# Sparse attention mix: the sum over candidate rows moves from the vector engine to identity matmuls accumulating in PSUM

A Trainium2 kernel in raw Bass, reviewed for correctness before it was run.

## The reference

~~~python
import numpy as np
import jax
import jax.numpy as jnp
def _softmax(x, axis=-1):
    return jax.nn.softmax(x, axis=axis)
def _gelu(x):
    return jax.nn.gelu(x, approximate=True)
def _silu(x):
    return jax.nn.silu(x)
def _sigmoid(x):
    return jax.nn.sigmoid(x)
def _layernorm(x, axis=-1, eps=1e-05):
    m = jnp.mean(x, axis=axis, keepdims=True)
    v = jnp.var(x, axis=axis, keepdims=True)
    return (x - m) / jnp.sqrt(v + eps)
def _scatter_add(tgt, idx, src, axis=0):
    return tgt.at[idx].add(src)
def _segment_sum(src, seg, n):
    return jax.ops.segment_sum(src, seg, n)
kernel_name = 'mk_adj_preln_d2_adj_r2_489404'
def setup_inputs(seed: int=0):
    np.random.seed(seed)
    _w = jnp.asarray
    def _rec_inputs():
        import jax
        import jax.numpy as jnp
        _gk = jax.random.key(seed)
        x = -0.0002928 + 1 * jax.random.normal(jax.random.fold_in(_gk, 1), (8192, 256), jnp.float32)
        _a = jax.random.bernoulli(jax.random.fold_in(_gk, 2), 0.000244141, (8192, 8192))
        adj = _a.astype(jnp.int32)
        return (x, adj)
    x, adj = _rec_inputs()
    def _L0_gnn_setup():
        import jax, jax.numpy as jnp
        import numpy as np
        N = 4096
        D_IN = 256
        D_OUT = 256
        key = jax.random.key(seed)
        k1, k2, k3, k4 = jax.random.split(key, 4)
        node_feats = jax.random.normal(k1, (N, D_IN), dtype=jnp.float32)
        adj_matrix = jax.random.randint(k2, (N, N), 0, 2, dtype=jnp.int32)
        w_self = jax.random.normal(k3, (D_OUT, D_IN), dtype=jnp.float32) * D_IN ** (-0.5)
        w_neigh = jax.random.normal(k4, (D_OUT, D_IN), dtype=jnp.float32) * D_IN ** (-0.5)
        return {'node_feats': node_feats, 'adj_matrix': adj_matrix, 'w_self': w_self, 'w_neigh': w_neigh}
    _L0_gnn_all = _L0_gnn_setup()
    _L0_gnn_in = {k: v for k, v in _L0_gnn_all.items() if k in ('w_self', 'w_neigh')}
    del _L0_gnn_all
    def _L1_gnn_setup():
        import jax, jax.numpy as jnp
        import numpy as np
        NEG_SLOPE = 0.2
        N, IN_DIM, OUT_DIM, N_HEADS = (2048, 256, 256, 4)
        D_K = OUT_DIM // N_HEADS
        key = jax.random.key(seed)
        k1, k2, k3, k4, k5 = jax.random.split(key, 5)
        H = jax.random.normal(k1, (N, IN_DIM), dtype=jnp.float32)
        A = jax.random.randint(k2, (N, N), 0, 2, dtype=jnp.int32)
        W = jax.random.normal(k3, (IN_DIM, OUT_DIM), dtype=jnp.float32) * (1.0 / np.sqrt(IN_DIM))
        a_l = jax.random.normal(k4, (N_HEADS, D_K), dtype=jnp.float32) * 0.1
        a_r = jax.random.normal(k5, (N_HEADS, D_K), dtype=jnp.float32) * 0.1
        return {'H': H, 'A': A, 'W': W, 'a_l': a_l, 'a_r': a_r}
    _L1_gnn_all = _L1_gnn_setup()
    _L1_gnn_in = {k: v for k, v in _L1_gnn_all.items() if k in ('W', 'a_l', 'a_r')}
    del _L1_gnn_all
    return {'x': x, 'adj': adj, 'L0_gnn_w_self': _L0_gnn_in['w_self'], 'L0_gnn_w_neigh': _L0_gnn_in['w_neigh'], 'L1_gnn_W': _L1_gnn_in['W'], 'L1_gnn_a_l': _L1_gnn_in['a_l'], 'L1_gnn_a_r': _L1_gnn_in['a_r']}
def reference(x, adj, L0_gnn_w_self, L0_gnn_w_neigh, L1_gnn_W, L1_gnn_a_l, L1_gnn_a_r):
    import jax
    import jax.numpy as jnp
    def _L0_gnn_ref(node_feats, adj_matrix, w_self, w_neigh):
        import jax, jax.numpy as jnp
        import numpy as np
        N = 4096
        D_IN = 256
        D_OUT = 256
        adj_f = adj_matrix.astype(node_feats.dtype)
        s = adj_f @ node_feats[:, 0]
        has_neigh = jnp.sum(adj_matrix, axis=1) > 0
        s = jnp.where(has_neigh, s, jnp.zeros_like(s))
        neigh_term = s[:, None] * jnp.sum(w_neigh, axis=1)[None, :]
        return jax.nn.relu(node_feats @ w_self.T + neigh_term)
    def _L1_gnn_ref(H, A, W, a_l, a_r):
        import jax, jax.numpy as jnp
        import numpy as np
        NEG_SLOPE = 0.2
        N, IN_DIM, OUT_DIM, N_HEADS = (2048, 256, 256, 4)
        D_K = OUT_DIM // N_HEADS
        n = H.shape[0]
        mask = A + jnp.eye(n, dtype=A.dtype) > 0
        Wh = (H @ W).reshape(n, N_HEADS, D_K)
        sl = jnp.einsum('nhd,hd->nh', Wh, a_l)
        sr = jnp.einsum('nhd,hd->nh', Wh, a_r)
        e = jax.nn.leaky_relu(sl[:, :, None] + sr.T[None, :, :], negative_slope=NEG_SLOPE)
        e = jnp.where(mask[:, None, :], e, -jnp.inf)
        alpha = jnp.nan_to_num(jax.nn.softmax(e, axis=2), nan=0.0)
        out = jnp.einsum('nhm,mhd->nhd', alpha, Wh).reshape(n, OUT_DIM)
        return jax.nn.elu(out)
    h = jnp.maximum(_layernorm(x, axis=-1), 0.0)
    x = x + _L0_gnn_ref(h, adj, L0_gnn_w_self, L0_gnn_w_neigh)
    h = jnp.maximum(_layernorm(x, axis=-1), 0.0)
    x = x + _L1_gnn_ref(h, adj, L1_gnn_W, L1_gnn_a_l, L1_gnn_a_r)
    return x
_drawn_inputs = setup_inputs
def setup_inputs(seed=0):
    import zlib
    import numpy as np
    out = dict(_drawn_inputs(seed))
    spreads = {}
    factors = {'L1_gnn_a_l': 32.675}
    for name, (base, spread) in spreads.items():
        noise = np.random.default_rng([zlib.crc32(name.encode()), seed]).standard_normal(out[name].shape)
        drawn = base * np.exp(spread * noise) if base else spread * noise
        out[name] = jnp.asarray(drawn.astype(out[name].dtype))
    for name, factor in factors.items():
        out[name] = (out[name] * factor).astype(out[name].dtype)
    return out
~~~

## The kernel before

This version passed the check below.

Parts that the change does not touch are left out, as marked.

~~~python
from contextlib import ExitStack
import concourse.bass as bass
from concourse import mybir
F32 = mybir.dt.float32
I32 = mybir.dt.int32
U32 = mybir.dt.uint32
ALU = mybir.AluOpType
ACT = mybir.ActivationFunctionType
AX = mybir.AxisListType
P = 128
EPS = 1e-5
SLOPE = 0.2
RING = 3
PEELED = 3
SENT = 8
SLOTS = 16
NEAR = 8
ALWAYS = 6
CAND = SLOTS + 1
ABSENT = 65536.0
FAR = 1e30
def preln_gnn_gat_kernel(nc, x, adj, w_self, w_neigh, w_gat, a_l, a_r, out):
    N, D = x.shape
    HEADS, DK = a_l.shape
    TILES = N // P
    HALF = N // 2
    DC = D // P
    ROW = D + 2 * HEADS
    SR, SL = D, D + HEADS
    XCH = 8
    ROUNDS = TILES // RING
    assert TILES == RING * ROUNDS + 1 and D == 2 * P and HEADS * DK == D
    SORT, UPD, SCORE, MIX = 4, 2, 4, 4
    KEY0 = HALF - 0.5
    OVF, SORTED = 7, 23
    KEYS = SORTED + SLOTS
    h0_dram = nc.dram_tensor("h0_table", [N, 1], F32, kind="Internal").ap()
    row_dram = nc.dram_tensor("row_table", [N, ROW], F32, kind="Internal").ap()
    x_tiles = x.rearrange("(t p) d -> p t d", p=P)
    with ExitStack() as ctx:
        def sb(name, shape, dt=F32):
            return ctx.enter_context(nc.sbuf_tensor(name, shape, dt))
        def ps(name):
            return ctx.enter_context(nc.psum_tensor(name, [P, 512], F32))
        def sem(name):
            return ctx.enter_context(nc.semaphore(name))
        def ring(name, shape, dt=F32):
            return [sb(f"{name}{i}", shape, dt) for i in range(RING)]
        big = sb("big", [P, 2 * RING * (HALF + SENT)], I32)
        A = [big[:, s * (HALF + SENT):(s + 1) * (HALF + SENT)] for s in range(2 * RING)]
        bigf = big[:].bitcast(F32)
        G = [bigf[:, i * CAND * ROW:(i + 1) * CAND * ROW].rearrange("p (j c) -> p j c", c=ROW) for i in range(RING)]
        at = (2 * RING - 1) * (HALF + SENT)
        w_raw, wn_raw, wneighT = (bigf[:, at + i * DC * D:at + (i + 1) * DC * D].rearrange("p (c d) -> p c d", c=DC)
                                  for i in range(3))
        al_b, ar_b, wa_tmp = (bigf[:, at + (3 * DC + i) * D:at + (3 * DC + i + 1) * D] for i in range(3))
        X = sb("x_rows", [P, TILES, D])
        keys_all = sb("keys_all", [P, TILES, SLOTS])
        stat0 = sb("stat0", [P, TILES, 6])
        mean0 = sb("mean0", [P, TILES])
        rstd0 = sb("rstd0", [P, TILES])
        nmr0 = sb("nmr0", [P, TILES])
        tmp0 = sb("tmp0", [P, TILES])
        h0c = sb("h0_columns", [P, TILES])
        h0r = sb("h0_rows", [TILES, P])
        ident = sb("ident", [P, P])
        ones = sb("ones", [P, P])
        eps = sb("eps", [P, 1])
# ... lines 69 to 141 left out
        def behind(k, r, lag):
            return k + (r - lag) // RING, (r - lag) % RING
        def later_round(k):
            return not isinstance(k, int) or k > 0
        def wait_alone(eng, sem, value):
# ... lines 147 to 149 left out
            eng.wait_ge(sem, value)
        def run(eng, *stages):
            def step(k, r):
                for stage, lag in stages:
# ... lines 154 to 161 left out
            for t in range(RING * ROUNDS, TILES + max(lag for _, lag in stages)):
                step(t // RING, t % RING)
        def x_tile(k, r):
            return X[:, bass.ds(num(k, r), 1), :].rearrange("p a d -> p (a d)")
        with nc.Block() as block:
# ... lines 167 to 184 left out
            def _(pool):
                nc.gpsimd.memset(ident[:], 0.0).then_inc(pool_consts, 1)
                nc.gpsimd.iota(rown[:], [[-P, TILES]], base=0, channel_multiplier=-1,
                               allow_small_or_imprecise_dtypes=True).then_inc(pool_consts, 1)
                nc.gpsimd.iota(mcol[:], [[1, P]], base=0, channel_multiplier=0,
                               allow_small_or_imprecise_dtypes=True).then_inc(pool_consts, 1)
                pool.wait_ge(pool_consts, 3)
                nc.gpsimd.affine_select(out=ident[:], in_=ident[:], compare_op=ALU.not_equal, fill=1.0,
# ... lines 193 to 197 left out
                def ask(r, j, signal):
                    nc.gpsimd.indirect_dma_start(
                        out=h0g[r][:, j:j + 1], out_offset=None, in_=h0_dram[:, :],
                        in_offset=bass.IndirectOffsetOnAxis(ap=nbr[r][:, j:j + 1], axis=0),
                        bounds_check=N - 1, oob_is_err=False).then_inc(signal, 16)
                def gather(k, r):
                    t = num(k, r)
                    wait_alone(pool, sort_step, (t + 1) * SORT)
                    if later_round(k):
                        wait_alone(pool, counted, t - RING + 1)
# ... lines 208 to 230 left out
            def _(dve):
# ... lines 232 to 238 left out
                for c in range(TILES // XCH):
                    dve.wait_ge(x_in[c], 16)
                    for t in range(c * XCH, (c + 1) * XCH):
                        last = nc.vector.bn_stats(stat0[:, t, :], X[:, t, :])
                last.then_inc(stat0_done, 1)
                dve.wait_ge(stat0_done, 1)
                def ln(ins, n):
# ... lines 246 to 257 left out
                ln(nc.vector.tensor_tensor(h0c[:], h0c[:], nmr0[:], ALU.add), 6)
                nc.vector.tensor_scalar(h0c[:], h0c[:], 0.0, None, ALU.max).then_inc(h0_done, 1)
                dve.wait_ge(w_in, 16 * 5)
                dve.wait_ge(consts, 1)
# ... lines 262 to 280 left out
                def sort(k, r):
                    t = num(k, r)
                    def step(ins, n):
                        ins.then_inc(sort_step, 1)
                        if n < SORT:
                            wait_alone(dve, sort_step, t * SORT + n)
                    if later_round(k):
                        wait_alone(dve, keys_kept, t - RING + 1)
# ... lines 289 to 295 left out
                def update(k, r):
                    t = num(k, r)
                    def step(ins, n):
                        ins.then_inc(upd_step, 1)
                        wait_alone(dve, upd_step, t * UPD + n)
                    wait_alone(dve, u_ready, t + 1)
                    step(nc.vector.scalar_tensor_tensor(x_tile(k, r), p_u[r][:, 0:D], 0.0, x_tile(k, r), ALU.max, ALU.add), 1)
# ... lines 303 to 315 left out
            def _(act):
# ... lines 317 to 321 left out
                for i, dst in enumerate((wselfT[:], wneighT)):
                    act.wait_ge(w_turned, i + 1)
                    nc.scalar.copy(dst.rearrange("p c d -> p (c d)"), p_u[i][:]).then_inc(w_copied, 1)
                act.wait_ge(vs_done, 1)
                nc.scalar.copy(vsum[:], p_u[2][:, 0:D]).then_inc(vs_copied, 1)
                act.wait_ge(ln0_step, 3)
                nc.scalar.activation(tmp0[:], tmp0[:], ACT.Sqrt, bias=eps[:], scale=1.0 / D).then_inc(sd0_done, 1)
# ... lines 329 to 332 left out
                def make_keys(k, r):
                    t = num(k, r)
                    act.wait_ge(searched, 2 * t + 2)
                    if later_round(k):
                        act.wait_ge(sort_step, (t - RING + 1) * SORT)
                        act.wait_ge(valid_ready, t - RING + 1)
                    nc.scalar.activation(near_half[r][:], found[r][:, 0:8], ACT.Copy, bias=KEY0, scale=-1.0
# ... lines 340 to 342 left out
                def list_neighbours(k, r):
                    t = num(k, r)
                    act.wait_ge(sort_step, (t + 1) * SORT)
                    if later_round(k):
                        act.wait_ge(h0_near[r], k * 16 * NEAR)
                        act.wait_ge(h0_far, t - RING + 1)
                    sorted_keys = keys[r][:, SORTED:KEYS]
                    nc.scalar.activation(nbr[r][:], sorted_keys, ACT.Copy, bias=KEY0, scale=-1.0).then_inc(nbr_ready, 1)
                    nc.scalar.copy(keys_all[:, bass.ds(t, 1), :].rearrange("p a j -> p (a j)"), sorted_keys
                                   ).then_inc(keys_kept, 1)
                def keep_counts(k, r):
# ... lines 354 to 359 left out
                    act.wait_ge(count_copied, 2 * t + 2)
                    nc.scalar.copy(degree_int[0:1, bass.ds(t, 1)], degree[0:1, bass.ds(t, 1)]).then_inc(degree_ready, 1)
                def first_norm(k, r):
                    t = num(k, r)
                    if later_round(k):
                        wait_alone(act, h_turned, t - RING + 1)
                    nc.scalar.activation(h[r][:], x_tile(k, r), ACT.Relu, bias=nmr0[:, bass.ds(t, 1)],
                                         scale=rstd0[:, bass.ds(t, 1)]).then_inc(h_ready, 1)
                    act.wait_ge(h_turned, t + 1)
                    if later_round(k):
                        act.wait_ge(u_ready, t - RING + 1)
                    nc.scalar.copy(hT[r][:], p_hT[:, 0:D]).then_inc(hT_ready, 1)
                def sum_neighbours(k, r):
# ... lines 373 to 376 left out
                    act.wait_ge(s_summed, t + 1)
                    nc.scalar.activation(sdiag[r][:], ident[:], ACT.Copy, scale=svec[r][:]).then_inc(sdiag_ready, 1)
                def deviation(k, r):
                    act.wait_ge(mv_ready, num(k, r) + 1)
# ... lines 381 to 392 left out
                def write_rows(k, r):
# ... lines 394 to 398 left out
                    act.wait_ge(row_copied, t + 1)
                    act.dma_start(row_dram[bass.ds(t * P, P), :], rows[r][:]).then_inc(row_out[r], 16)
                run(act, (list_neighbours, 1), (keep_counts, 1), (first_norm, 2), (deviation, 3), (second_norm, 4),
                    (write_rows, 4), (sum_neighbours, 2), (make_keys, 0))
# ... lines 403 to 405 left out
            def _(pe):
                pe.wait_ge(w_in, 16 * 5)
                pe.wait_ge(pool_consts, 5)
                for i, raw in enumerate((w_raw, wn_raw)):
                    for c in range(DC):
                        for o in range(DC):
                            at_col = c * D + o * P
                            last = nc.tensor.transpose(p_u[i][:, at_col:at_col + P], raw[:, o, c * P:(c + 1) * P], ident[:])
                    last.then_inc(w_turned, 1)
                pe.wait_ge(w_copied, 2)
                pe.wait_ge(consts, 1)
                for c in range(DC):
                    last = nc.tensor.matmul(p_u[2][:, 0:D], ones[:], wneighT[:, c, :], start=(c == 0), stop=(c == DC - 1))
                last.then_inc(vs_done, 1)
                pe.wait_ge(h0_done, 1)
                nc.tensor.transpose(p_cnt[0:TILES, 0:P], h0c[:], ident[:]).then_inc(h0_turned, 1)
                pe.wait_ge(h0_copied, 1)
                pe.wait_ge(vs_copied, 1)
                pe.wait_ge(wa_step, 4 * DC)
                def count(k, r):
                    t = num(k, r)
                    pe.wait_ge(valid_ready, t + 1)
                    if not (isinstance(t, int) and t == 0):
                        pe.wait_ge(degree_ready, t)
                    nc.tensor.matmul(p_cnt[:, 0:KEYS], ones[:], valid[r][:], start=True, stop=True).then_inc(counted, 1)
                def turn_first(k, r):
                    t = num(k, r)
# ... lines 433 to 435 left out
                    for c in range(DC):
                        last = nc.tensor.transpose(p_hT[:, c * P:(c + 1) * P], h[r][:, c * P:(c + 1) * P], ident[:])
                    last.then_inc(h_turned, 1)
                def first_product(k, r):
                    t = num(k, r)
                    pe.wait_ge(hT_ready, t + 1)
                    if later_round(k):
                        pe.wait_ge(upd_step, (t - RING) * UPD + 1)
                    for c in range(DC):
                        nc.tensor.matmul(p_u[r][:, 0:D], hT[r][:, c * P:(c + 1) * P], wselfT[:, c, :],
                                         start=(c == 0), stop=False)
                    pe.wait_ge(sdiag_ready, t + 1)
                    nc.tensor.matmul(p_u[r][:, 0:D], sdiag[r][:], vsum[:], start=False, stop=True).then_inc(u_ready, 1)
                def table_rows(k, r):
                    t = num(k, r)
# ... lines 451 to 453 left out
                    for c in range(DC):
                        last = nc.tensor.transpose(p_gT[:, c * P:(c + 1) * P], g[r][:, c * P:(c + 1) * P], ident[:])
                    last.then_inc(g_turned, 1)
                    pe.wait_ge(gT_ready, t + 1)
                    if not (isinstance(t, int) and t == 0):
                        pe.wait_ge(row_copied, t)
                    for c in range(DC):
                        last = nc.tensor.matmul(p_row[:, 0:ROW], gT[r][:, c * P:(c + 1) * P], wx[:, c, :],
                                                start=(c == 0), stop=(c == DC - 1))
                    last.then_inc(row_ready, 1)
                run(pe, (count, 1), (turn_first, 2), (table_rows, 4), (first_product, 2))
        tiles_listed, list_step = sem("tiles_listed"), sem("list_step")
# ... lines 466 to 469 left out
        D_STEPS = 7
# ... lines 471 to 481 left out
        with nc.Block() as block:
            @block.sync
            def _(sp):
                def load(i, t):
                    sp.wait_ge(d_free, i + 1)
                    sp.dma_start(x_at(t), x[bass.ds(t * P, P), :]).then_inc(d_in, 16)
                    for s in range(2):
                        sp.dma_start(A[s][:, 0:HALF], adj[bass.ds(t * P, P), s * HALF:(s + 1) * HALF]).then_inc(d_in, 16)
                        sp.dma_start(h0_all[s], h0_dram[s * HALF:(s + 1) * HALF, :].rearrange("n o -> o n")
                                     .broadcast_to([P, HALF])).then_inc(d_in, 16)
                each_dense_tile(sp, load)
            @block.vector
            def _(dve):
# ... lines 495 to 507 left out
                nc.vector.tensor_copy(dense_count[:], dense_sum[:])
                nc.vector.tensor_scalar(dense_tile[:], order[:], -1.0, 0.0, ALU.add, ALU.max).then_inc(tiles_listed, 1)
                dve.sem_inc(d_free, 1)
                def sums(i, t):
# ... lines 512 to 530 left out
            def _(act):
                def norms(i, t):
                    wait_alone(act, d_in, (i + 1) * 16 * 5)
                    nc.scalar.activation(h[0][:], x_at(t), ACT.Relu, bias=nmr0[:, bass.ds(t, 1)],
                                         scale=rstd0[:, bass.ds(t, 1)]).then_inc(d_h, 1)
                    act.wait_ge(d_hT, i + 1)
                    nc.scalar.copy(hT[0][:], p_hT[:, 0:D]).then_inc(d_hT_copied, 1)
# ... lines 538 to 545 left out
                    act.wait_ge(d_row_copied, i + 1)
                    act.dma_start(row_dram[bass.ds(t * P, P), :], rows[0][:]).then_inc(d_out, 16)
                    act.wait_ge(d_out, (i + 1) * 16)
                    act.sem_inc(d_free, 1)
                each_dense_tile(act, norms)
            @block.tensor
            def _(pe):
                def products(i, t):
                    pe.wait_ge(d_h, i + 1)
                    for c in range(DC):
                        last = nc.tensor.transpose(p_hT[:, c * P:(c + 1) * P], h[0][:, c * P:(c + 1) * P], ident[:])
                    last.then_inc(d_hT, 1)
                    pe.wait_ge(d_hT_copied, i + 1)
                    for c in range(DC):
                        last = nc.tensor.matmul(p_u[0][:, 0:D], hT[0][:, c * P:(c + 1) * P], wselfT[:, c, :],
                                                start=(c == 0), stop=(c == DC - 1))
                    last.then_inc(d_u, 1)
                    pe.wait_ge(d_g, i + 1)
                    for c in range(DC):
                        last = nc.tensor.transpose(p_gT[:, c * P:(c + 1) * P], g[0][:, c * P:(c + 1) * P], ident[:])
                    last.then_inc(d_gT, 1)
                    pe.wait_ge(d_gT_copied, i + 1)
                    for c in range(DC):
                        last = nc.tensor.matmul(p_row[:, 0:ROW], gT[0][:, c * P:(c + 1) * P], wx[:, c, :],
                                                start=(c == 0), stop=(c == DC - 1))
                    last.then_inc(d_row, 1)
                each_dense_tile(pe, products)
        tables_ready, table_step = sem("tables_ready"), sem("table_step")
        lists_ready, self_in = sem("lists_ready"), [sem(f"self_in{i}") for i in range(RING)]
        rows_in = [sem(f"rows_in{i}") for i in range(RING)]
        score_step, shifted, exp_done = sem("score_step"), sem("shifted"), sem("exp_done")
        mix_step, mixed, mixed_exp, low_ready = sem("mix_step"), sem("mixed"), sem("mixed_exp"), sem("low_ready")
        res_step, res_ready = sem("res_step"), sem("res_ready")
        res_out = [sem(f"res_out{i}") for i in range(RING)]
        lists, mixv, low, res = nbr, h, y, g
        at = RING * CAND * ROW
        penalty = bigf[:, at:at + TILES * CAND].rearrange("p (t j) -> p t j", j=CAND)
        gone = bigf[:, at + TILES * CAND:at + TILES * (CAND + SLOTS)].rearrange("p (t j) -> p t j", j=SLOTS)
        with nc.Block() as block:
            @block.sync
            def _(sp):
                def own_rows(k, r):
                    t = num(k, r)
                    if later_round(k):
                        sp.wait_ge(mixed, t - RING + 1)
                    sp.dma_start(G[r][:, 0, :], row_dram[bass.ds(t * P, P), :]).then_inc(self_in[r], 16)
                def write(k, r):
                    t = num(k, r)
                    sp.wait_ge(res_ready, t + 1)
                    sp.dma_start(out[bass.ds(t * P, P), :], res[r][:]).then_inc(res_out[r], 16)
                run(sp, (own_rows, 0), (write, 3))
                for r in range(RING):
                    sp.wait_ge(res_out[r], 16 * len(range(r, TILES, RING)))
            @block.gpsimd
            def _(pool):
                pool.wait_ge(tables_ready, 1)
                def ask(r, j, signal):
                    nc.gpsimd.indirect_dma_start(
                        out=G[r][:, j + 1, :], out_offset=None, in_=row_dram[:, :],
                        in_offset=bass.IndirectOffsetOnAxis(ap=lists[r][:, j:j + 1], axis=0),
                        bounds_check=N - 1, oob_is_err=False).then_inc(signal, 16)
                def gather(k, r):
                    t = num(k, r)
                    wait_alone(pool, lists_ready, t + 1)
                    if later_round(k):
                        wait_alone(pool, mixed, t - RING + 1)
                    for j in range(ALWAYS):
                        ask(r, j, rows_in[r])
                    due = pool.value_load(due_int[0:1, bass.ds(t, 1)], min_val=16 * ALWAYS, max_val=16 * SLOTS)
                    with pool.If(due > 16 * ALWAYS):
                        ask(r, ALWAYS, rows_in[r])
                        with pool.If(due > 16 * (ALWAYS + 1)):
                            ask(r, ALWAYS + 1, rows_in[r])
                            with pool.If(due > 16 * (ALWAYS + 2)):
                                ask(r, ALWAYS + 2, rows_in[r])
                                with pool.If(due > 16 * (ALWAYS + 3)):
                                    for j in range(ALWAYS + 3, SLOTS):
                                        ask(r, j, rows_in[r])
                run(pool, (gather, 0))
            @block.scalar
            def _(act):
                def list_rows(k, r):
                    t = num(k, r)
                    if later_round(k):
                        act.wait_ge(mixed, t - RING + 1)
                    nc.scalar.activation(lists[r][:], keys_all[:, bass.ds(t, 1), :].rearrange("p a j -> p (a j)"),
                                         ACT.Copy, bias=KEY0, scale=-1.0).then_inc(lists_ready, 1)
                def exps(k, r):
                    act.wait_ge(shifted, num(k, r) + 1)
                    nc.scalar.activation(pr[r][:], sc[r][:], ACT.Exp).then_inc(exp_done, 1)
                def elu_low(k, r):
                    t = num(k, r)
                    act.wait_ge(mixed, t + 1)
                    if later_round(k):
                        act.wait_ge(res_ready, t - RING + 1)
                    nc.scalar.activation(low[r][:], mixv[r][:], ACT.Exp).then_inc(mixed_exp, 1)
                    act.wait_ge(mixed_exp, t + 1)
                    nc.scalar.activation(low[r][:], low[r][:], ACT.Relu, bias=1.0, scale=-1.0).then_inc(low_ready, 1)
                run(act, (list_rows, 0), (elu_low, 2), (exps, 1))
            @block.vector
            def _(dve):
                def table(ins, n):
                    ins.then_inc(table_step, 1)
                    dve.wait_ge(table_step, n)
                nc.vector.tensor_scalar(due[:], degree[:], float(ALWAYS), 16.0, ALU.max, ALU.mult)
                table(nc.vector.tensor_scalar(due_all[:], degree[:], float(ALWAYS + 3), 16.0 * SLOTS,
                                              ALU.is_gt, ALU.mult), 1)
                nc.vector.tensor_tensor(due_int[:], due[:], due_all[:], ALU.max).then_inc(tables_ready, 1)
                nc.vector.memset(penalty[:, :, 0], 0.0)
                nc.vector.tensor_scalar(gone, keys_all[:], KEY0 + 0.5 - N, -FAR, ALU.is_lt, ALU.mult)
                table(nc.vector.tensor_tensor(penalty[:, :, 1:CAND], keys_all[:],
                                              rown[:].rearrange("p (t o) -> p t o", o=1).broadcast_to([P, TILES, SLOTS]),
                                              ALU.is_equal), 2)
                table(nc.vector.scalar_tensor_tensor(penalty[:, :, 1:CAND], penalty[:, :, 1:CAND], -FAR, gone,
                                                     ALU.mult, ALU.add), 3)
                due_of = [dve.alloc_register(f"due{i}") for i in range(RING)]
                due_total = [dve.alloc_register(f"due_total{i}") for i in range(RING)]
                for r in range(RING):
                    dve.reg_mov(due_total[r], 0)
                def heads(ap, n):
                    return ap.rearrange("p (o h) -> p o h", o=1).broadcast_to([P, n, HEADS])
                def after_score(k, r, n):
                    dve.wait_ge(score_step, num(k, r) * SCORE + n)
                def read_due(k, r):
                    t = num(k, r)
                    dve.reg_mov(due_of[r], dve.value_load(due_int[0:1, bass.ds(t, 1)], min_val=16 * ALWAYS, max_val=16 * SLOTS))
                    dve.reg_add(due_total[r], due_total[r], due_of[r])
                def score(k, r):
                    wait_alone(dve, self_in[r], (k + 1) * 16)
                    dve.wait_ge(rows_in[r], dve.snap(due_total[r]))
                    nc.vector.tensor_tensor(sc[r][:], G[r][:, :, SR:SR + HEADS], heads(G[r][:, 0, SL:SL + HEADS], CAND),
                                            ALU.add).then_inc(score_step, 1)
                def mask(k, r):
                    after_score(k, r, 1)
                    out_of_it = penalty[:, bass.ds(num(k, r), 1), :].rearrange("p a (j o) -> p (a j) o", o=1
                                                                              ).broadcast_to([P, CAND, HEADS])
                    nc.vector.tensor_tensor(sc[r][:], sc[r][:], out_of_it, ALU.add).then_inc(score_step, 1)
                def leaky(k, r):
                    after_score(k, r, 2)
                    nc.vector.scalar_tensor_tensor(sc2[r][:], sc[r][:], SLOPE, sc[r][:], ALU.mult, ALU.max
                                                   ).then_inc(score_step, 1)
                def highest(k, r):
                    after_score(k, r, 3)
                    nc.vector.tensor_reduce(mx[r][:], sc2[r][:].rearrange("p j h -> p h j"), AX.X, ALU.max
                                            ).then_inc(score_step, 1)
                def shift(k, r):
                    after_score(k, r, 4)
                    nc.vector.tensor_tensor(sc[r][:], sc2[r][:], heads(mx[r][:], CAND), ALU.subtract).then_inc(shifted, 1)
                def after_mix(k, r, n):
                    dve.wait_ge(mix_step, num(k, r) * MIX + n)
                def sum_exps(k, r):
                    dve.wait_ge(exp_done, num(k, r) + 1)
                    nc.vector.tensor_reduce(den[r][:], pr[r][:].rearrange("p j h -> p h j"), AX.X, ALU.add
                                            ).then_inc(mix_step, 1)
                def invert(k, r):
                    after_mix(k, r, 1)
                    nc.vector.reciprocal(rden[r][:], den[r][:]).then_inc(mix_step, 1)
                def weights(k, r):
                    after_mix(k, r, 2)
                    nc.vector.tensor_tensor(pr[r][:], pr[r][:], heads(rden[r][:], CAND), ALU.mult).then_inc(mix_step, 1)
                def mix(k, r):
                    def weigh(n):
                        after_mix(k, r, 3)
                        w = pr[r][:, 0:n, :].rearrange("p j (h o) -> p j h o", o=1).broadcast_to([P, n, HEADS, DK])
                        wh = G[r][:, 0:n, 0:D]
                        nc.vector.tensor_tensor(wh.rearrange("p j (h k) -> p j h k", h=HEADS),
                                                wh.rearrange("p j (h k) -> p j h k", h=HEADS), w, ALU.mult
                                                ).then_inc(mix_step, 1)
                        after_mix(k, r, 4)
                        nc.vector.tensor_reduce(mixv[r][:], wh.rearrange("p j d -> p d j"), AX.X, ALU.add
                                                ).then_inc(mixed, 1)
                    filled = dve.snap(due_of[r])
                    with dve.If(filled > 16 * (ALWAYS + 1)):
                        with dve.If(filled > 16 * (ALWAYS + 2)):
                            weigh(CAND)
                        with dve.Else():
                            weigh(ALWAYS + 3)
                    with dve.Else():
                        with dve.If(filled > 16 * ALWAYS):
                            weigh(ALWAYS + 2)
                        with dve.Else():
                            weigh(ALWAYS + 1)
                def add_high(k, r):
                    if later_round(k):
                        dve.wait_ge(res_out[r], k * 16)
                    dve.wait_ge(mixed, num(k, r) + 1)
                    nc.vector.scalar_tensor_tensor(res[r][:], mixv[r][:], 0.0, x_tile(k, r), ALU.max, ALU.add
                                                   ).then_inc(res_step, 1)
                def add_low(k, r):
                    t = num(k, r)
                    dve.wait_ge(res_step, t + 1)
                    dve.wait_ge(low_ready, t + 1)
                    nc.vector.tensor_tensor(res[r][:], res[r][:], low[r][:], ALU.subtract).then_inc(res_ready, 1)
                run(dve, (read_due, 0), (score, 0), (add_high, 1), (mask, 0), (leaky, 0), (highest, 0), (shift, 0),
                    (add_low, 1), (sum_exps, 0), (invert, 0), (weights, 0), (mix, 0))
        e_free, e_in, e_block_in, e_block_free = sem("e_free"), sem("e_in"), sem("e_block_in"), sem("e_block_free")
        e_diag, e_spread, e_args, e_exps, e_turned, e_copied, e_product = (
            sem(f"e_{n}") for n in ("diag", "spread", "args", "exps", "turned", "copied", "product"))
        e_step, e_tile_step, e_low, e_low_exp, e_res, e_out = (
            sem(f"e_{n}") for n in ("step", "tile_step", "low", "low_exp", "res", "out"))
        BLOCKS = HALF // P
        E_STEPS, E_TILE_STEPS = 12, 7
        off = [2 * (HALF + SENT)]
        def take(width):
            off[0] += width
            return bigf[:, off[0] - width:off[0]]
        e_self, e_rows, e_mask, e_neg = take(ROW), take(ROW), take(P), take(P)
        e_dg, e_raw, e_sc, e_p, e_pT = (take(HEADS * P) for _ in range(5))
        e_rel, e_mx, e_bm, e_new, e_dc, e_corr, e_sum, e_l = (take(HEADS) for _ in range(8))
        e_acc, e_lowv = take(D), take(D)
        def per_head(ap):
            return ap.rearrange("p (h m) -> p h m", h=HEADS)
        def over_columns(ap, n):
            return ap.rearrange("p (h o) -> p h o", o=1).broadcast_to([P, HEADS, n])
        def every_head(ap):
            return ap.rearrange("p (o m) -> p o m", o=1).broadcast_to([P, HEADS, P])
        def each_block(eng, i, body):
            for s in range(2):
                with eng.Fori(0, BLOCKS) as b:
                    body((i * 2 + s) * BLOCKS + b, s, b)
        with nc.Block() as block:
            @block.sync
            def _(sp):
                def load(i, t):
                    sp.wait_ge(e_free, i + 1)
                    for s in range(2):
                        sp.dma_start(A[s][:, 0:HALF], adj[bass.ds(t * P, P), s * HALF:(s + 1) * HALF]).then_inc(e_in, 16)
                    sp.dma_start(e_self, row_dram[bass.ds(t * P, P), :]).then_inc(e_in, 16)
                    def block_rows(n, s, b):
                        sp.wait_ge(e_block_free, n + 1)
                        sp.dma_start(e_rows, row_dram[bass.ds(b * P + s * HALF, P), :]).then_inc(e_block_in, 16)
                    each_block(sp, i, block_rows)
                    sp.wait_ge(e_res, i + 1)
                    sp.dma_start(out[bass.ds(t * P, P), :], res[0][:]).then_inc(e_out, 16)
                    sp.wait_ge(e_out, (i + 1) * 16)
                    sp.sem_inc(e_free, 1)
                each_dense_tile(sp, load)
            @block.vector
            def _(dve):
                dve.sem_inc(e_free, 1)
                dve.sem_inc(e_block_free, 1)
                def attend(i, t):
# ... lines 788 to 796 left out
                    def one_block(n, s, b):
# ... lines 798 to 822 left out
                        wait_alone(dve, e_product, n + 1)
                        nc.vector.tensor_tensor(e_acc, e_acc, p_u[2][:, 0:D], ALU.add).then_inc(e_block_free, 1)
                        wait_alone(dve, e_block_free, n + 2)
                        dve.sem_inc(e_step, 1)
# ... lines 827 to 837 left out
            def _(act):
                def exps(i, t):
                    def one_block(n, s, b):
                        act.wait_ge(e_args, n + 1)
                        nc.scalar.activation(e_corr, e_dc, ACT.Exp)
                        nc.scalar.activation(e_p, e_sc, ACT.Exp).then_inc(e_exps, 1)
                        act.wait_ge(e_turned, n + 1)
                        nc.scalar.copy(e_pT, p_u[1][:]).then_inc(e_copied, 1)
                    each_block(act, i, one_block)
                    act.wait_ge(e_low, i + 1)
                    nc.scalar.activation(e_lowv, e_lowv, ACT.Exp).then_inc(e_low_exp, 1)
                each_dense_tile(act, exps)
            @block.tensor
            def _(pe):
                def products(i, t):
                    def one_block(n, s, b):
                        pe.wait_ge(e_diag, n + 1)
                        nc.tensor.matmul(p_u[0][:], ones[:], e_dg, start=True, stop=True).then_inc(e_spread, 1)
                        pe.wait_ge(e_exps, n + 1)
                        for q in range(HEADS):
                            last = nc.tensor.transpose(p_u[1][:, q * P:(q + 1) * P], e_p[:, q * P:(q + 1) * P], ident[:])
                        last.then_inc(e_turned, 1)
                        pe.wait_ge(e_copied, n + 1)
                        for q in range(HEADS):
                            last = nc.tensor.matmul(p_u[2][:, q * DK:(q + 1) * DK], e_pT[:, q * P:(q + 1) * P],
                                                    e_rows[:, q * DK:(q + 1) * DK], start=True, stop=True)
                        last.then_inc(e_product, 1)
                    each_block(pe, i, one_block)
                each_dense_tile(pe, products)
_INS = ["x", "adj", "L0_gnn_w_self", "L0_gnn_w_neigh", "L1_gnn_W", "L1_gnn_a_l", "L1_gnn_a_r"]
def kernel(**inputs):
# ... lines 869 to 874 left out
    for name in _INS:
        a = _np.ascontiguousarray(inputs[name])
        arrays[f"in_{name}_dram"] = a
        args.append(nc.dram_tensor(f"in_{name}_dram", a.shape, _mybir.dt.from_np(a.dtype), kind="ExternalInput").ap())
    args.append(nc.dram_tensor("out_0_dram", inputs["x"].shape, _mybir.dt.float32, kind="ExternalOutput").ap())
# ... lines 880 to 883 left out
~~~

## The change

The vector engine used to weight each tile's gathered rows and then reduce them over candidates, which was its longest stage. This version leaves only the weighting there. The tensor engine adds the weighted rows into `p_u[r]` through identity matmuls, taking only as many rows as the tile's `due_int` asks for. ELU and the residual then read the sum straight from PSUM, and the stage lags shift so that each engine has other work while the matmuls run.

~~~diff
--- before.py
+++ after.py
@@ -29,9 +29,9 @@
     SR, SL = D, D + HEADS
     XCH = 8
     ROUNDS = TILES // RING
     assert TILES == RING * ROUNDS + 1 and D == 2 * P and HEADS * DK == D
-    SORT, UPD, SCORE, MIX = 4, 2, 4, 4
+    SORT, UPD, SCORE, MIX = 4, 2, 4, 3
     KEY0 = HALF - 0.5
     OVF, SORTED = 7, 23
     KEYS = SORTED + SLOTS
     h0_dram = nc.dram_tensor("h0_table", [N, 1], F32, kind="Internal").ap()
@@ -573,12 +573,12 @@
         tables_ready, table_step = sem("tables_ready"), sem("table_step")
         lists_ready, self_in = sem("lists_ready"), [sem(f"self_in{i}") for i in range(RING)]
         rows_in = [sem(f"rows_in{i}") for i in range(RING)]
         score_step, shifted, exp_done = sem("score_step"), sem("shifted"), sem("exp_done")
-        mix_step, mixed, mixed_exp, low_ready = sem("mix_step"), sem("mixed"), sem("mixed_exp"), sem("low_ready")
+        mix_step, weighed, mixed, mixed_exp, low_ready = sem("mix_step"), sem("weighed"), sem("mixed"), sem("mixed_exp"), sem("low_ready")
         res_step, res_ready = sem("res_step"), sem("res_ready")
         res_out = [sem(f"res_out{i}") for i in range(RING)]
-        lists, mixv, low, res = nbr, h, y, g
+        lists, low, res = nbr, y, g
         at = RING * CAND * ROW
         penalty = bigf[:, at:at + TILES * CAND].rearrange("p (t j) -> p t j", j=CAND)
         gone = bigf[:, at + TILES * CAND:at + TILES * (CAND + SLOTS)].rearrange("p (t j) -> p t j", j=SLOTS)
         with nc.Block() as block:
@@ -637,12 +637,12 @@
                     t = num(k, r)
                     act.wait_ge(mixed, t + 1)
                     if later_round(k):
                         act.wait_ge(res_ready, t - RING + 1)
-                    nc.scalar.activation(low[r][:], mixv[r][:], ACT.Exp).then_inc(mixed_exp, 1)
+                    nc.scalar.activation(low[r][:], p_u[r][:, 0:D], ACT.Exp).then_inc(mixed_exp, 1)
                     act.wait_ge(mixed_exp, t + 1)
                     nc.scalar.activation(low[r][:], low[r][:], ACT.Relu, bias=1.0, scale=-1.0).then_inc(low_ready, 1)
-                run(act, (list_rows, 0), (elu_low, 2), (exps, 1))
+                run(act, (list_rows, 0), (elu_low, 3), (exps, 1))
             @block.vector
             def _(dve):
                 def table(ins, n):
                     ins.then_inc(table_step, 1)
@@ -702,43 +702,61 @@
                     nc.vector.reciprocal(rden[r][:], den[r][:]).then_inc(mix_step, 1)
                 def weights(k, r):
                     after_mix(k, r, 2)
                     nc.vector.tensor_tensor(pr[r][:], pr[r][:], heads(rden[r][:], CAND), ALU.mult).then_inc(mix_step, 1)
-                def mix(k, r):
-                    def weigh(n):
+                def weigh(k, r):
+                    def weigh_rows(n):
                         after_mix(k, r, 3)
                         w = pr[r][:, 0:n, :].rearrange("p j (h o) -> p j h o", o=1).broadcast_to([P, n, HEADS, DK])
-                        wh = G[r][:, 0:n, 0:D]
-                        nc.vector.tensor_tensor(wh.rearrange("p j (h k) -> p j h k", h=HEADS),
-                                                wh.rearrange("p j (h k) -> p j h k", h=HEADS), w, ALU.mult
-                                                ).then_inc(mix_step, 1)
-                        after_mix(k, r, 4)
-                        nc.vector.tensor_reduce(mixv[r][:], wh.rearrange("p j d -> p d j"), AX.X, ALU.add
-                                                ).then_inc(mixed, 1)
+                        wh = G[r][:, 0:n, 0:D].rearrange("p j (h k) -> p j h k", h=HEADS)
+                        nc.vector.tensor_tensor(wh, wh, w, ALU.mult).then_inc(weighed, 1)
                     filled = dve.snap(due_of[r])
                     with dve.If(filled > 16 * (ALWAYS + 1)):
                         with dve.If(filled > 16 * (ALWAYS + 2)):
-                            weigh(CAND)
+                            weigh_rows(CAND)
                         with dve.Else():
-                            weigh(ALWAYS + 3)
+                            weigh_rows(ALWAYS + 3)
                     with dve.Else():
                         with dve.If(filled > 16 * ALWAYS):
-                            weigh(ALWAYS + 2)
+                            weigh_rows(ALWAYS + 2)
                         with dve.Else():
-                            weigh(ALWAYS + 1)
+                            weigh_rows(ALWAYS + 1)
                 def add_high(k, r):
                     if later_round(k):
                         dve.wait_ge(res_out[r], k * 16)
                     dve.wait_ge(mixed, num(k, r) + 1)
-                    nc.vector.scalar_tensor_tensor(res[r][:], mixv[r][:], 0.0, x_tile(k, r), ALU.max, ALU.add
+                    nc.vector.scalar_tensor_tensor(res[r][:], p_u[r][:, 0:D], 0.0, x_tile(k, r), ALU.max, ALU.add
                                                    ).then_inc(res_step, 1)
                 def add_low(k, r):
                     t = num(k, r)
                     dve.wait_ge(res_step, t + 1)
                     dve.wait_ge(low_ready, t + 1)
                     nc.vector.tensor_tensor(res[r][:], res[r][:], low[r][:], ALU.subtract).then_inc(res_ready, 1)
-                run(dve, (read_due, 0), (score, 0), (add_high, 1), (mask, 0), (leaky, 0), (highest, 0), (shift, 0),
-                    (add_low, 1), (sum_exps, 0), (invert, 0), (weights, 0), (mix, 0))
+                run(dve, (read_due, 0), (score, 0), (add_low, 2), (mask, 0), (leaky, 0), (highest, 0), (shift, 0),
+                    (add_high, 1), (sum_exps, 0), (invert, 0), (weights, 0), (weigh, 0))
+            @block.tensor
+            def _(pe):
+                def sum_rows(k, r):
+                    t = num(k, r)
+                    def add(j, start=False, stop=False):
+                        return nc.tensor.matmul(p_u[r][:, 0:D], ident[:], G[r][:, j, 0:D], start=start, stop=stop)
+                    filled = pe.value_load(due_int[0:1, bass.ds(t, 1)], min_val=16 * ALWAYS, max_val=16 * SLOTS)
+                    pe.wait_ge(weighed, t + 1)
+                    if later_round(k):
+                        pe.wait_ge(res_ready, t - RING + 1)
+                    add(0, start=True)
+                    with pe.If(filled > 16 * ALWAYS):
+                        add(ALWAYS + 1)
+                        with pe.If(filled > 16 * (ALWAYS + 1)):
+                            add(ALWAYS + 2)
+                            with pe.If(filled > 16 * (ALWAYS + 2)):
+                                for j in range(ALWAYS + 3, CAND):
+                                    add(j)
+                    for j in range(1, ALWAYS + 1):
+                        last = add(j, stop=(j == ALWAYS))
+                    last.then_inc(mixed, 1)
+                pe.wait_ge(tables_ready, 1)
+                run(pe, (sum_rows, 0))
         e_free, e_in, e_block_in, e_block_free = sem("e_free"), sem("e_in"), sem("e_block_in"), sem("e_block_free")
         e_diag, e_spread, e_args, e_exps, e_turned, e_copied, e_product = (
             sem(f"e_{n}") for n in ("diag", "spread", "args", "exps", "turned", "copied", "product"))
         e_step, e_tile_step, e_low, e_low_exp, e_res, e_out = (
~~~

## The check

The check is the build for the chip, then a run in the instruction-level simulator with its race detector on. The run must end, and the outputs must be finite and agree with the reference within bounds. The ways it can end:

A. it passes
B. a data race: two accesses to the same memory (SBUF, PSUM or DRAM) that nothing orders, a PSUM bank conflict among them
C. a semaphore race: a wait that different increments can meet, or an increment or clear that is not ordered with a wait and can change what the wait sees
D. deadlock or hang: instructions wait on each other for ever, whether the build finds the cycle, the simulator stops, or the run times out
E. NaN or inf turns up in an output or on the way
F. wrong values: finite, but they differ from the reference by more than the check allows
G. a read of memory that was never written or still holds another tile's data, or an access out of bounds
H. the build refuses the kernel: no space, an operand or instruction that the hardware rules do not allow, or a check of the builder such as low-precision accumulation
I. the chip stops the program with an error

## The review, before the run

**PSUM bank `p_u[r]`: the riskiest place.** The bank now has one writer and two readers.
- PE writes it in `sum_rows`.
- ACT reads it with `nc.scalar.activation(low[r][:], p_u[r][:, 0:D], ACT.Exp)`.
- DVE reads it with `scalar_tensor_tensor(res[r][:], p_u[r][:, 0:D], 0.0, x_tile(k, r), ...)`.

Writer against readers is ordered. Both readers wait for `mixed >= t+1`, which the last matmul raises. The rewrite three tiles later waits `pe.wait_ge(res_ready, t - RING + 1)`. `res_ready` comes from `add_low`, which waited on both `res_step` (DVE read done) and `low_ready` (ACT read done).

Reader against reader is not ordered. For tile u-2:
- `add_high(u-2)` runs in DVE step u-1, after `shift(u-1)`.
- `elu_low(u-2)` has lag 3 and runs in ACT step u+1, after `exps(u-1)` and `list_rows(u+1)`.
- `exps(u-1)` waits only for `shifted >= u`, raised by `shift(u-1)`, just before `add_high(u-2)`.
- `list_rows(u+1)` waits for `mixed >= u-1`, and so does `add_high(u-2)`.
- `elu_low(u-2)` also waits for `res_ready >= u-4`, which concerns tile u-5.

No wait on ACT covers `res_step`, and `add_high` does not wait for `mixed_exp`. When PE finishes late, the same `mixed` increment releases DVE into the bank and ACT into a 16-element copy followed by its own read of that bank.

Both reads cover 128 partitions and the same 256 columns. The Trainium skill's PSUM page counts two different engines reading one bank and quadrant together as a collision. Previously `mixv` was in SBUF, where two readers are harmless. Had `add_high` kept its place before `shift`, lag 3 would have ordered the pair through `exps`.

**G[r].** DVE weights in place and raises `weighed`; PE waits `weighed >= t+1`. The refill by SP and Pool waits for `mixed`, now raised by PE's last in-order read. Safe.

**Row sets.** `due_int` is 96, 112, 128, 144 or 256. DVE weights 7, 8, 9, 17 and 17 rows. PE adds 0..6, then 7 above 96, 8 above 112, and 9..16 above 128. The sets match. Ungathered rows at 144 were already scored and reduced before this change, so finiteness is unchanged.

**Counts.** `MIX` is 3: `sum_exps`, `invert` and `weights` raise 3t+1..3t+3, and the waits ask for exactly those. `weighed` and `mixed` each rise once per tile in every branch.

**Accumulation.** `add(0, start=True)` always runs first and `add(ALWAYS, stop=True)` last. The conditional adds lie between on the same engine and bank. Output is 256 fp32 columns in one bank.

**Deadlock.** `add_low(t-2)` in DVE step t needs `elu_low(t-2)` in ACT step t+1. That step first needs `mixed` of tile t-2 and, from step t, `exps(t-1)`. DVE supplied both inputs by step t-1. `add_high(t-1)` needs PE on t-1, which needs `weighed` of t-1 and `add_low(t-4)`, both earlier. Tail steps cover lag 3.

**Other buffers.** `low[r]` is rewritten after `res_ready` of t-3. `res[r]` waits for `res_out`. `pr[r]` is rewritten after `shift(t)`, which follows `add_high(t-3)` and hence `weighed` of t-3. `due_int` is read on PE after `tables_ready`.

**Build and numerics.** `value_load` and `If` on PE follow the Pool pattern. Rows of `big` bitcast to fp32 already serve as moving operands (`e_rows`). The identity sum changes the order of fp32 additions. `mixv` has no remaining use in the visible code.

Least trust: the unordered ACT and DVE reads of `p_u[r]`. The main doubt is whether the detector counts a read against a read in one bank.

A 0.36, B 0.53, C 0.02, D 0.03, E 0.01, F 0.02, G 0.01, H 0.02, I 0.00
Forecast: B.

## The result

The version failed with a data race.

~~~text
PsumBankConflict: PSUM bank conflict (core 0): Activation READ(p_u0) and the earlier DVE READ(p_u0) both use PSUM bank 0, partitions 0-31, and nothing orders them: the earlier instruction is DVE instruction #844 and engine Activation is only synchronized with DVE instructions through #843. Two engines may not access one 2048-byte PSUM bank within the same 32-partition quadrant at the same time, reads included and whether or not their bytes overlap (here partitions 0-127 on DVE and 0-127 on Activation): the bank is one single-ported RAM per partition and the hardware does not arbitrate. On trn2 the NEFF runs to completion and NRT reports TRAINIUM_NC_ERROR_TYPE_PSUM_COLLISION (NRT_EXEC_COMPLETED_WITH_ERR, code 1004), a colliding read can return corrupted data and a colliding Activation or DVE write is mostly dropped; measured for every pairing of a PE write, an Activation read or write and a DVE read or write in one block, clean across quadrants and across banks. Order the two with a semaphore wait, or put them on different banks. (neuron-cc's scheduler fences such pairs, in a pass concourse does not run; Tile serializes the accesses to each PSUM bank.)
Prior Instruction I-4659 : DVE TensorScalarPtr wait:S[mixed]>=1 out=[dt.float32@g0_set:[[256, 128], [1, 256]]] in=[dt.float32@p_u0_set:[[512, 128], [1, 256]], 0, dt.float32@x_rows_set:[[16384, 128], [1, 256]]] op0=AluOpType.max reverse0=False op1=AluOpType.add reverse1=False apply_transpose=False is_tensor_scalar_addr=False is_scalar_tensor_tensor=True is_tensor_tensor_scan=False negate_second_output=False  update:S[res_step]++1
Current Instruction I-4417 : ACT Activation wait:S[mixed]>=1 out=[dt.float32@low0_set:[[256, 128], [1, 256]]] in=[dt.float32@p_u0_set:[[512, 128], [1, 256]], 0, 1, 0] func=ActivationFunctionType.Exp  update:S[mixed_exp]++1
~~~

## The repair

A later version passed the same check. Against the failing version:

~~~diff
--- before.py
+++ after.py
@@ -629,19 +629,19 @@
                     if later_round(k):
                         act.wait_ge(mixed, t - RING + 1)
                     nc.scalar.activation(lists[r][:], keys_all[:, bass.ds(t, 1), :].rearrange("p a j -> p (a j)"),
                                          ACT.Copy, bias=KEY0, scale=-1.0).then_inc(lists_ready, 1)
                 def exps(k, r):
                     act.wait_ge(shifted, num(k, r) + 1)
                     nc.scalar.activation(pr[r][:], sc[r][:], ACT.Exp).then_inc(exp_done, 1)
                 def elu_low(k, r):
                     t = num(k, r)
-                    act.wait_ge(mixed, t + 1)
+                    act.wait_ge(res_step, t + 1)
                     if later_round(k):
                         act.wait_ge(res_ready, t - RING + 1)
                     nc.scalar.activation(low[r][:], p_u[r][:, 0:D], ACT.Exp).then_inc(mixed_exp, 1)
                     act.wait_ge(mixed_exp, t + 1)
                     nc.scalar.activation(low[r][:], low[r][:], ACT.Relu, bias=1.0, scale=-1.0).then_inc(low_ready, 1)
                 run(act, (list_rows, 0), (elu_low, 3), (exps, 1))
             @block.vector
             def _(dve):
                 def table(ins, n):
~~~

## Why

**The fault.** The sum over candidates now stays in PSUM, and two engines read it there. On DVE, `add_high` reads `p_u[r][:, 0:D]` with `scalar_tensor_tensor`. On ACT, `elu_low` reads the same columns with `nc.scalar.activation(low[r][:], p_u[r][:, 0:D], ACT.Exp)`. Before its read, the one wait each makes on this tile is `mixed >= t + 1`. That orders each reader after the PE write, but it does not order one reader against the other.

In the version before, both stages read `mixv`, an alias of `h` in SBUF. They were just as unordered there, but SBUF has no bank rule against two readers.

**How the message comes about.** Both printed instructions wait for `S[mixed]>=1`, and `mixed` rises once per tile, so the tile is 0 and `r` is 0.
- The DVE instruction writes `g0`, which is `res[0]`. It is `add_high` of tile 0.
- The ACT instruction has `func=ActivationFunctionType.Exp` and reads `p_u0`. It is `elu_low` of tile 0.

With lag 1, DVE reaches `add_high` of tile 0 in step 1, directly after `shift` of tile 1. With lag 3, ACT reaches `elu_low` of tile 0 in step 3. Before that read, ACT's latest wait on a DVE instruction of this pipeline is `act.wait_ge(shifted, num(k, r) + 1)` in `exps` of tile 1, run in step 2. In step 3, `list_rows` of tile 3 waits for `mixed >= 1`, which is raised by PE.

ACT therefore knows of DVE up to `shift` of tile 1, and the next DVE instruction is the bank read. That fits "only synchronized with DVE instructions through #843" against an earlier instruction `#844`. The message does not name #843; that it is `shift` of tile 1 is inferred from the stage order.

The order of stages contributes. This version moved `add_high` from before `mask` to after `shift`. In its old place, with `elu_low` at lag 3, the wait on `shifted` would have covered it for every tile but the last, after which no further `shift` comes (not run).

**The repair.** One line changes: `act.wait_ge(mixed, t + 1)` in `elu_low` becomes `act.wait_ge(res_step, t + 1)`. `add_high` carries `.then_inc(res_step, 1)` on the reading instruction itself, and the code shown raises `res_step` nowhere else, so `t + 1` means that DVE's read of tile `t` has completed. `add_high` had itself waited for `mixed >= t + 1`, so ACT is still ordered after PE's last matmul.

This is a cure, not a silencing: the two reads can no longer overlap. The repaired version passed.

**No cycle is added.** `add_high` of tile `t` stands in DVE step `t+1`, and `elu_low` of tile `t` stands later, in ACT step `t+3`. The latest ACT work that DVE waits for before that `add_high` is `low_ready` of tile `t-1`, raised in ACT step `t+2`, before that `elu_low`.

**What has nothing to do with it.** `MIX = 3`, the `weighed` semaphore, the order and flags of the identity matmuls, the branches on `filled` and `pe.wait_ge(res_ready, t - RING + 1)` are unchanged in the version that passed.

**Not settled.** The failing run stopped at this conflict, so it shows nothing of the values. The message proves that order was missing; it does not show that the two reads overlapped in time.

## On a chip

By the Trainium skill's PSUM page it would do harm whenever the two reads overlap: a ScalarE read against a VectorE read of one bank and quadrant was measured on trn2 to raise `PSUM_COLLISION` (status 1004), with mostly wrong data for the colliding readers. Both reads here cover 256 columns on all 128 partitions, and one `mixed` increment can release both engines when PE is late; how often they would overlap in this kernel was not run.

## The review in hindsight

The review named the fault and the letter. The deciding step was to set the readers of `p_u[r]` against each other after the writer had been cleared against both: "Reader against reader is not ordered." It then listed the latest waits ACT passes before `elu_low` and found that the last one on DVE ends at `shift`, one stage short of `add_high`. That fits the gap between #843 and #844 in the message.

It also saw why the same pair was harmless in SBUF, and that the old place of `add_high` would have been covered through `exps`. The second point, as the review put it, is too wide: for the last tile no later `shift` exists, so `exps` would not have covered that tile (not run).

The remaining hedge, "whether the detector counts a read against a read in one bank", was wider than it needed to be. The PSUM page it cited says that reads against reads collide, and the check lists a PSUM bank conflict among its data races. The checks of row sets, counts and buffer reuse are consistent with the repair, which changed none of those lines.

## What to carry to other kernels

When a buffer moves from SBUF to PSUM, list its readers again and order every pair of them on different engines, because two reads of one bank and quadrant at the same time collide just as a read and a write do. A shared wait on the producer orders neither reader against the other; let one wait on a semaphore that the other's read raises. When pipeline stages are also reordered, find the last instruction of the other engine that a wait covers and see whether the access falls before or after it, for the last tile as well as the first.
